# A change to a kernel

A Trainium2 kernel in raw Bass. Each change is traced through the code before it is run; then its result is given, and at the end why.

## The inputs

From the reference program:

~~~python
kernel_name = 'mk_gnn_preln_d4_gnn_r32_6ed1b3'
~~~

The reference program's inputs, by name, type and shape:

~~~text
x: float32 [3125, 128]
src: int32 [50000]
dst: int32 [50000]
edge_attr_128: float32 [50000, 128]
edge_attr_16: float32 [50000, 16]
edge_attr_4: float32 [50000, 4]
L0_gnn_W: float32 [4, 128, 32]
L0_gnn_att_src: float32 [4, 32]
L0_gnn_att_dst: float32 [4, 32]
L0_gnn_bias: float32 [4, 32]
L0_gnn_gamma: float32 [128]
L0_gnn_beta: float32 [128]
L1_gnn_We: float32 [128, 128]
L1_gnn_be: float32 [128]
L1_gnn_W1: float32 [256, 128]
L1_gnn_b1: float32 [128]
L1_gnn_W2: float32 [128, 128]
L1_gnn_b2: float32 [128]
L2_gnn_t_emb: float32 [512]
L2_gnn_c1_w1: float32 [260, 128]
L2_gnn_c1_b1: float32 [128]
L2_gnn_c1_g: float32 [128]
L2_gnn_c1_bt: float32 [128]
L2_gnn_c1_w2: float32 [128, 128]
L2_gnn_c1_b2: float32 [128]
L2_gnn_c2_w1: float32 [260, 128]
L2_gnn_c2_b1: float32 [128]
L2_gnn_c2_g: float32 [128]
L2_gnn_c2_bt: float32 [128]
L2_gnn_c2_w2: float32 [128, 128]
L2_gnn_c2_b2: float32 [128]
L2_gnn_tm_w: float32 [512, 128]
L2_gnn_tm_b: float32 [128]
L2_gnn_n1_g: float32 [128]
L2_gnn_n1_b: float32 [128]
L2_gnn_n2_g: float32 [128]
L2_gnn_n2_b: float32 [128]
L2_gnn_qw: float32 [128, 128]
L2_gnn_qb: float32 [128]
L2_gnn_kw: float32 [128, 128]
L2_gnn_kb: float32 [128]
L2_gnn_vw: float32 [128, 128]
L2_gnn_vb: float32 [128]
L2_gnn_ew: float32 [4, 8]
L2_gnn_eb: float32 [8]
L2_gnn_ow: float32 [128, 128]
L2_gnn_ob: float32 [128]
L2_gnn_an_g: float32 [128]
L2_gnn_an_b: float32 [128]
L3_gnn_W: float32 [128, 128]
L3_gnn_edge_w: float32 [16, 128]
L3_gnn_b: float32 [128]
~~~

## The kernel

This version passes the check below. Parts that the changes do not touch are left out, as marked.

~~~python
import concourse.bass as bass
from concourse import mybir
from contextlib import ExitStack
F32 = mybir.dt.float32
I32 = mybir.dt.int32
U8 = mybir.dt.uint8
ALU = mybir.AluOpType
ACT = mybir.ActivationFunctionType
AX = mybir.AxisListType
N = 3125
E = 50000
D = 128
P = 128
BN = 32
NBUK = -(-N // BN)
TILES = -(-N // P)
NP = TILES * P
NB = NP // BN
EP = 125
# ... lines 20 to 26 stand in the diff
MGROUPS = NB // GB
MSLOTS = NB * CAPS
MW = MG * P
OVER = MSLOTS * P
SLOTS_MIN = (E - CAP + NBUK * (P - 1)) // P
TRIPS = -(-SLOTS_MIN // (RING * GS))
GROUPS = TRIPS * RING
SLOTS = GROUPS * GS
REC = 152
META = 24
TR = 96
CH = 400
NCH = NP // CH
BF16 = mybir.dt.bfloat16
BIG = 1.0e30
EPS = 1e-5
class Chain:
    def __init__(self, eng, sem, base=0):
        self.eng, self.sem, self.base, self.k = eng, sem, base, 0
    def __call__(self, ins):
        self.k += 1
        ins.then_inc(self.sem, 1)
        self.eng.wait_ge(self.sem, self.base + self.k)
class Build:
    def __init__(self, nc, ctx):
        self.nc, self.ctx, self.n = nc, ctx, 0
    def name(self, s):
        self.n += 1
        return f"{s}_{self.n}"
    def sb(self, s, shape, dt=F32, ctx=None):
        return (ctx or self.ctx).enter_context(self.nc.sbuf_tensor(self.name(s), shape, dt))
    def ps(self, s, shape, ctx, dt=F32):
        return ctx.enter_context(self.nc.psum_tensor(self.name(s), shape, dt))
    def sem(self, s):
        self.sems.append(self.nc.alloc_semaphore(self.name(s)))
        return self.sems[-1]
    def dram(self, s, shape, dt=F32):
        return self.nc.dram_tensor(self.name(s), shape, dt, kind="Internal").ap()
def phase(f):
    def run(nc, B, *args, **kw):
        B.sems = []
        f(nc, B, *args, **kw)
        nc.clear_and_free_semaphores(B.sems)
# ... lines 70 to 86 left out
def span(n, size):
    return slice(n * size, (n + 1) * size) if isinstance(n, int) else bass.ds(n * size, size)
def at(start, size):
    return slice(start, start + size) if isinstance(start, int) else bass.ds(start, size)
# ... lines 91 to 98 left out
def constants(nc, B, A, K):
# ... lines 100 to 114 left out
    K.spread = {4: B.sb("spread4", [TR, P], BF16), 8: B.sb("spread8", [TR, 2 * P], BF16)}
# ... lines 116 to 132 left out
    with ExitStack() as ph:
        att = B.sb("att", [P, 2, D], ctx=ph)
        prod = B.sb("prod", [P, 2, D], ctx=ph)
# ... lines 136 to 209 left out
        def _(ve):
# ... lines 211 to 229 left out
            for heads, t in ((4, sp4), (8, sp8)):
                link(nc.vector.tensor_copy(K.spread[heads][:, :], t[:, :, :].rearrange("p h n -> p (h n)")))
            ve.wait_ge(s_w, loads[0])
            w0 = K.w0[:, 0:D]
            for j in range(2):
                link(nc.vector.tensor_tensor(prod[:, j, :], w0, att[:, j, :], ALU.mult))
                link(nc.vector.tensor_reduce(K.w0[:, D + 4 * j:D + 4 * j + 4],
                                             prod[:, j, :].rearrange("p (h f) -> p h f", h=4),
                                             AX.X, ALU.add))
            for t, rows in [(K.ca[0], D), (K.ca[1], D), (K.cb[0], D), (K.cb[1], D),
                            (K.cs[0], TR), (K.cs[1], TR)]:
                t3 = t[:, :].rearrange("p (g k) -> p g k", g=8)
                link(nc.vector.tensor_reduce(gm[0:rows, 0, :], t3, AX.X, ALU.add))
                link(nc.vector.tensor_scalar(gm[0:rows, 1, :], gm[0:rows, 0, :], 1.0 / 16, None, ALU.mult))
                link(nc.vector.tensor_tensor(t3, t3, bc(gm[0:rows, 1, :].unsqueeze(2), [rows, 8, 16]),
# ... lines 245 to 259 left out
def rank_edges(nc, B, A, K):
# ... lines 261 to 270 left out
    with ExitStack() as ph:
# ... lines 272 to 310 left out
        def _(po):
# ... lines 312 to 316 left out
            po.sem_inc(s_add, 1)
# ... lines 318 to 323 left out
        def _(ve):
# ... lines 325 to 333 left out
            nc.vector.tensor_reduce(cnt[:, :], mask[:, :, :], AX.X, ALU.add).then_inc(s_cnt, 1)
# ... lines 335 to 346 left out
            for k in range(4):
                link(nc.vector.tensor_scalar(cmp[:, :], ends[:, :], K.slotid[:, k:k + 1], None, ALU.is_le))
                link(nc.vector.tensor_reduce(sb_f[:, k:k + 1], cmp[:, :], AX.X, ALU.add))
# ... lines 350 to 391 left out
def scatter_records(nc, B, A, K):
    W = 8
# ... lines 394 to 399 left out
    with ExitStack() as ph:
# ... lines 401 to 407 left out
        attr = A["edge_attr_128"].rearrange("(p j) d -> p j d", p=EP)
        @block.sync
        def _(sp):
# ... lines 411 to 413 left out
            with sp.Fori(0, STEPS // 2) as i:
                for g in range(2):
                    sp.wait_ge(s_free, i * 2 + g + 1)
                    sp.dma_start(stage[:, g, :, 0:D], attr[:, bass.ds(i * (2 * W) + g * W, W), :]).then_inc(s_attr[g], 16)
        @block.gpsimd
        def _(po):
            with po.Fori(0, STEPS // 2) as i:
                for g in range(2):
                    po.wait_ge(s_attr[g], i * 16 + 16)
                    po.wait_ge(s_stage, i * 2 + g + 1)
                    po.sem_inc(s_go, 1)
# ... lines 425 to 438 left out
        def _(ve):
# ... lines 440 to 446 left out
            ve.sem_inc(s_free, 2)
            with ve.Fori(0, STEPS // 2) as i:
                for g in range(2):
                    ve.wait_ge(s_done[g], i * (16 * W) + 16 * W)
                    ve.sem_inc(s_free, 1)
@phase
def make_operands(nc, B, A, K, reg):
    G, ng = reg.slots, reg.groups
# ... lines 455 to 460 left out
    with ExitStack() as ph:
# ... lines 462 to 497 left out
        def _(ac):
            with guard(ac):
                ac.sem_inc(s_row, 1)
# ... lines 501 to 511 left out
        def _(ve):
            with guard(ve):
                nc.vector.memset(T[:, :, :], 0.0).then_inc(s_z, 1)
                ve.wait_ge(s_z, 1)
                ve.sem_inc(s_free, 2)
                ve.sem_inc(s_t, 1)
                with ve.Fori(0, ng // 2) as i:
                    for g in range(2):
# ... lines 520 to 534 left out
                        ve.sem_inc(s_free, 1)
@phase
def load_x(nc, B, A, K):
    s_in, s_z, s_tr, s_cp = B.sem("x_loaded"), B.sem("x_padded"), B.sem("x_transposed"), B.sem("x_copied")
    with ExitStack() as ph:
        xn = B.sb("xn", [P, TILES, D], F32, ph)
        ps = [B.ps("ps", [P, P], ph) for _ in range(2)]
# ... lines 542 to 556 left out
        def _(ve):
            nc.vector.memset(xn[:, full, :], 0.0).then_inc(s_z, 1)
            for t in range(TILES):
                ve.wait_ge(s_tr, t + 1)
                nc.vector.tensor_copy(K.X[:, t * P:(t + 1) * P], ps[t % 2][:, :]).then_inc(s_cp, 1)
@phase
def norm_nodes(nc, B, A, K):
    s_tr, s_xc, s_v, s_sd = B.sem("x_transposed"), B.sem("x_copied"), B.sem("stat_chain"), B.sem("deviations")
    s_sq, s_h, s_hb, s_hc = B.sem("roots"), B.sem("normed"), B.sem("h_transposed"), B.sem("h_copied")
    with ExitStack() as ph:
# ... lines 567 to 575 left out
        def _(pe):
            for t in range(TILES):
                if t >= 2:
                    pe.wait_ge(s_xc, t - 1)
                nc.tensor.transpose(psx[t % 2][:, :], K.X[:, t * P:(t + 1) * P], K.ident[:, :]).then_inc(s_tr, 1)
# ... lines 581 to 611 left out
def project_nodes(nc, B, K, pairs, width, table, row=None, scale=1.0):
# ... lines 613 to 615 left out
        ps = [B.ps("ps", [P, 512], ph) for _ in range(2)]
# ... lines 617 to 648 left out
def feature_product(nc, B, K, pairs, consume, steps, act=None):
    s_mm, s_v = B.sem("chunk_product"), B.sem("chunk_chain")
    with ExitStack() as ph:
        ps = [B.ps("ps", [P, 512], ph) for _ in range(2)]
# ... lines 653 to 670 left out
def group_norm(nc, B, K, X, gamma, beta, func, Y):
    s_mm, s_c, s_sq = B.sem("group_mean"), B.sem("centred"), B.sem("squared")
    s_var, s_rt, s_v, s_n, s_y = B.sem("group_var"), B.sem("root"), B.sem("norm_chain"), B.sem("normed"), B.sem("written")
    with ExitStack() as ph:
        sq = B.sb("sq", [P, 2, CH], F32, ph)
        rs = B.sb("rs", [P, 2, CH], F32, ph)
        ps = [B.ps("ps", [P, 512], ph) for _ in range(2)]
# ... lines 678 to 680 left out
        def _(pe):
            for c in range(NCH):
# ... lines 683 to 685 left out
                nc.tensor.matmul(ps[c % 2][:, 0:CH], K.gmean[:, :], X[:, sl], start=True, stop=True).then_inc(s_mm, 1)
# ... lines 687 to 689 left out
        def _(ac):
            for c in range(NCH):
                sl = slice(c * CH, (c + 1) * CH)
                ac.wait_ge(s_c, c + 1)
                nc.scalar.activation(sq[:, c % 2, :], X[:, sl], ACT.Square).then_inc(s_sq, 1)
                ac.wait_ge(s_v, 3 * c + 1)
                nc.scalar.activation(rs[:, c % 2, :], rs[:, c % 2, :], ACT.Sqrt).then_inc(s_rt, 1)
            for c in range(NCH):
                sl = slice(c * CH, (c + 1) * CH)
                ac.wait_ge(s_v, 3 * c + 3)
                nc.scalar.activation(Y[:, sl], X[:, sl], func, bias=beta[:, :], scale=gamma[:, :]).then_inc(s_y, 1)
        @block.vector
        def _(ve):
            link = Chain(ve, s_v)
            for c in range(NCH):
                sl = slice(c * CH, (c + 1) * CH)
                ve.wait_ge(s_mm, c + 1)
                nc.vector.tensor_tensor(X[:, sl], X[:, sl], ps[c % 2][:, 0:CH], ALU.subtract).then_inc(s_c, 1)
# ... lines 708 to 711 left out
                link(nc.vector.tensor_tensor(X[:, sl], X[:, sl], rs[:, c % 2, :], ALU.mult))
# ... lines 713 to 747 left out
def overflow_pass(nc, B, K, kind, gather=None, gw=0, linear=None, lw=0, store=None, tab=None, tw=0, ts=0,
              static=None, gcol=None, btcol=None, MX=None, heads=0, LG=None):
    uses_T = kind not in ("sum", "attr")
    is_max = kind in ("gatmax", "logits")
    NS = 2 if kind in ("gat", "attr", "attn") else 1
    HG = heads // 4 if heads else 0
    W = gw or lw
# ... lines 755 to 763 left out
    with ExitStack() as ph:
        rows = B.sb("rows", [P, RING, GS, W], F32, ph)
        idx = B.sb("idx", [P, RING, GS], I32, ph) if gw else None
        T = B.sb("T", [TR, RING, GS * P], F32, ph) if uses_T else None
        lg = B.sb("lg", [P, RING, GS, 8], F32, ph) if kind == "attn" else None
# ... lines 769 to 774 left out
        mx = B.sb("mx", [P, 2, GS], F32, ph)
        pe1 = B.ps("expanded", [P, GS, D], ph)
        pl = B.ps("edge_logits", [P, GS, 8], ph)
        pt = B.ps("logits_T", [heads, GS * P], ph) if is_max else None
        wT = B.sb("wT", [heads, GS * P], F32, ph) if is_max else None
        s_tt, s_tc = B.sem("logits_transposed"), B.sem("logits_copied")
        pm = [B.ps("spread", [P, GS, P], ph) for _ in range(2)] if is_max else None
        psum = B.ps("sums", [P, GS, 2, BN], ph)
        block = ph.enter_context(nc.Block())
        hv = {"gat": (4, 32), "attn": (8, 16)}.get(kind)
        @block.sync
        def _(sp):
            with overflowed(sp, K):
                with sp.Fori(0, TRIPS) as i:
                    for g in range(RING):
# ... lines 790 to 793 left out
                        else:
                            sp.dma_start(rows[:, g, :, :], linear[:, bass.ds(n * GS, GS), 0:W]).then_inc(s_rows[g], 16)
                        if kind == "attn":
# ... lines 797 to 799 left out
        if gw:
            @block.gpsimd
            def _(po):
                with overflowed(po, K):
                    with po.Fori(0, TRIPS) as i:
                        for g in range(RING):
                            po.wait_ge(s_idx[g], i * 16 + 16)
                            po.sem_inc(s_go, 1)
                            for k in range(GS):
                                nc.gpsimd.indirect_dma_start(
                                    out=rows[:, g, k, :], out_offset=None, in_=gather,
                                    in_offset=bass.IndirectOffsetOnAxis(ap=idx[:, g, k:k + 1], axis=0)).then_inc(s_rows[g], 16)
        @block.tensor
        def _(pe):
            with overflowed(pe, K):
                with pe.Fori(0, TRIPS) as i:
                    for g in range(RING):
# ... lines 817 to 821 left out
                        if kind in ("gat", "attn", "conv", "logits"):
                            wd = tw
                            for k in range(GS):
                                v = bucket(k)
                                o = pe1[:, k, 0:wd] if wd == D else pl[:, k, 0:wd]
                                mm = nc.tensor.matmul(o, T[0:BN, g, k * P:(k + 1) * P], tab[0:BN, bass.ds(v * ts, wd)],
                                                      start=True, stop=kind != "conv", skip_group_check=True)
                                if kind == "conv":
                                    mm = nc.tensor.matmul(o, T[:, g, k * P:(k + 1) * P], static[:, :], start=False,
                                                          stop=True, skip_group_check=True)
                                if kind == "logits":
# ... lines 833 to 835 left out
                        if kind == "prod":
# ... lines 837 to 840 left out
                        if is_max:
                            if kind == "gatmax":
# ... lines 843 to 846 left out
                            for k in range(GS):
                                a = rows[:, g, k, D:D + 4] if kind == "gatmax" else w[:, k, :]
                                mm = nc.tensor.transpose(pt[:, k * P:(k + 1) * P], a, K.ident[:, :])
                            mm.then_inc(s_tt, 1)
                            pe.wait_ge(s_tc, n + 1)
                            for hg in range(HG):
                                nc.tensor.matmul(pm[hg][:, :, :].rearrange("p k e -> p (k e)"),
                                                 K.neg[:, :, :].rearrange("p h n -> p (h n)"), T[:, g, :],
                                                 start=True, stop=False)
                                mm = nc.tensor.matmul(pm[hg][:, :, :].rearrange("p k e -> p (k e)"),
                                                      K.hs32[0:heads, hg, :], wT[:, :], start=False, stop=True)
                            mm.then_inc(s_sum, 1)
                        else:
                            if kind in ("sum", "attr"):
                                pe.wait_ge(s_rows[g], i * row_incs + row_incs)
                            pe.wait_ge(s_val, n + 1)
                            for k in range(GS):
                                src = rows[:, g, k, 0:D] if kind in ("sum", "attr") else m[:, k, :]
                                mm = nc.tensor.matmul(psum[:, k, 0, :], src, oh[:, k, :], start=True, stop=True,
                                                      skip_group_check=True)
                                if NS == 2:
                                    second = K.ones[:, :] if kind == "attr" else w[:, k, 0:hv[0]]
# ... lines 869 to 872 left out
        def _(ac):
            with overflowed(ac, K):
                with ac.Fori(0, TRIPS) as i:
                    for g in range(RING):
                        n = i * RING + g
                        if store is not None:
                            ac.wait_ge(s_rows[g], i * row_incs + row_incs)
                            s0, s1, dram = store
                            ac.dma_start(dram[:, bass.ds(n * GS, GS), :], rows[:, g, :, s0:s1]).then_inc(s_kept[g], 16)
                        if kind in ("gat", "attn"):
                            ac.wait_ge(s_lk, n + 1)
                            nc.scalar.activation(w[:, :, 0:hv[0]], z[:, :, 0:hv[0]], ACT.Exp).then_inc(s_act, 1)
                        if kind == "conv":
# ... lines 886 to 889 left out
                        if is_max:
                            ac.wait_ge(s_tt, n + 1)
                            nc.scalar.copy(wT[:, :], pt[:, :]).then_inc(s_tc, 1)
                        if kind == "logits":
                            ac.wait_ge(s_val, n + 1)
                            ac.dma_start(LG[:, bass.ds(n * GS, GS), :], w[:, :, :]).then_inc(s_lg[g], 16)
        per = {"gatmax": 5, "gat": 7, "sum": 4, "attr": 4, "conv": 19, "logits": 7, "attn": 4, "prod": 4}[kind]
        @block.vector
        def _(ve):
            with overflowed(ve, K):
                nc.vector.memset(psum[:, :, :, :], 0.0).then_inc(s_z, 1)
                ve.wait_ge(s_z, 1)
                ve.sem_inc(s_free, RING)
                with ve.Fori(0, TRIPS) as i:
                    link = Chain(ve, s_v, i * (per * RING))
                    for g in range(RING):
# ... lines 906 to 908 left out
                        if not is_max:
# ... lines 910 to 912 left out
                            if kind in ("sum", "attr"):
                                o.then_inc(s_val, 1)
                        if kind in ("gat", "attn", "conv", "prod", "logits"):
                            ve.wait_ge(s_exp, n + 1)
                        if kind not in ("sum", "attr", "gatmax"):
                            ve.wait_ge(s_rows[g], i * row_incs + row_incs)
                        r = rows[:, g, :, 0:D]
                        if kind == "gat":
                            link(nc.vector.tensor_tensor(w[:, :, 4:8], rows[:, g, :, D:D + 4], pl[:, :, 0:4], ALU.add))
# ... lines 922 to 924 left out
                            ve.sem_inc(s_lk, 1)
                        if kind == "attn":
# ... lines 927 to 929 left out
                        if kind in ("gat", "attn"):
                            ve.wait_ge(s_act, n + 1)
                            h, f = hv
                            for k in range(GS):
                                mm = nc.vector.tensor_tensor(m[:, k, :].rearrange("p (h f) -> p h f", h=h),
                                                             rows[:, g, k, 0:D].rearrange("p (h f) -> p h f", h=h),
                                                             bc(w[:, k, 0:h].unsqueeze(2), [P, h, f]), ALU.mult)
                            mm.then_inc(s_val, 1)
                        if kind == "prod":
                            nc.vector.tensor_tensor(m[:, :, :], r, pe1[:, :, :], ALU.mult).then_inc(s_val, 1)
                        if kind == "logits":
                            link(nc.vector.tensor_tensor(m[:, :, :], r, pe1[:, :, :], ALU.mult))
                            link(nc.vector.tensor_reduce(z[:, :, :].rearrange("p k h -> p (k h)"),
                                                         m[:, :, :].rearrange("p k (h f) -> p (k h) f", h=8), AX.X, ALU.add))
                            nc.vector.tensor_tensor(w[:, :, :], z[:, :, :], pl[:, :, :], ALU.add).then_inc(s_val, 1)
                        if kind == "conv":
                            nc.vector.tensor_tensor(m[:, :, :], r, pe1[:, :, :], ALU.add).then_inc(s_lk, 1)
                            ve.wait_ge(s_act, 2 * n + 1)
                            link(nc.vector.tensor_reduce(y[:, 0, :], sq[:, :, :].rearrange("p k (h f) -> p (k h) f", h=8),
                                                         AX.X, ALU.add))
# ... lines 950 to 952 left out
                            for _ in range(3):
                                link(nc.vector.scalar_tensor_tensor(out=y[:, 2, :], in0=y[:, 1, :], scalar=-0.5,
                                                                    in1=y[:, 0, :], op0=ALU.mult, op1=ALU.mult))
                                link(nc.vector.tensor_tensor(y[:, 2, :], y[:, 2, :], y[:, 1, :], ALU.mult))
                                link(nc.vector.scalar_tensor_tensor(out=y[:, 1, :], in0=y[:, 2, :], scalar=1.5,
                                                                    in1=y[:, 1, :], op0=ALU.add, op1=ALU.mult))
                            link(nc.vector.tensor_tensor(m[:, :, :].rearrange("p k (h f) -> p (k h) f", h=8),
                                                         m[:, :, :].rearrange("p k (h f) -> p (k h) f", h=8),
                                                         bc(y[:, 1, :].unsqueeze(2), [P, GS * 8, 16]), ALU.mult))
                            link(nc.vector.tensor_tensor(m[:, :, :], m[:, :, :], bc(gcol.unsqueeze(1), [P, GS, D]), ALU.mult))
                            link(nc.vector.tensor_tensor(sq[:, :, :], m[:, :, :], bc(btcol.unsqueeze(1), [P, GS, D]), ALU.add))
                            ve.sem_inc(s_lk, 1)
                            ve.wait_ge(s_act, 2 * n + 2)
                            ve.sem_inc(s_val, 1)
                        ve.wait_ge(s_sum, n + 1)
                        if is_max:
                            for hg in range(HG):
                                mm = nc.vector.tensor_reduce(mx[:, hg, :], pm[hg][:, :, :], AX.X, ALU.max)
                            link(mm)
                            for k in range(GS):
                                v = bucket(k)
                                dst = MX[:, :, bass.ds(v, 1)].rearrange("p g a -> p (g a)")
                                link(nc.vector.tensor_tensor(dst, dst, mx[:, 0:HG, k], ALU.max))
                        else:
                            for k in range(GS):
                                v = bucket(k)
                                dst = K.acc[:, 0:NS, bass.ds(v * BN, BN)]
                                link(nc.vector.tensor_tensor(dst, dst, psum[:, k, 0:NS, :], ALU.add))
                        if kind == "logits":
                            ve.wait_ge(s_lg[g], i * 16 + 16)
                        if store is not None:
                            ve.wait_ge(s_kept[g], i * 16 + 16)
                        ve.sem_inc(s_free, 1)
                    assert link.k == per * RING, (kind, link.k)
@phase
def bucket_pass(nc, B, K, kind, gather=None, gw=0, linear=None, lw=0, store=None, tab=None, tw=0, ts=0,
                static=None, gcol=None, btcol=None, MX=None, heads=0, LG=None):
    uses_T = kind not in ("sum", "attr")
    is_max = kind in ("gatmax", "logits")
    soft = kind in ("gat", "attn")
    wide = kind in ("conv", "prod", "logits")
    NS = 2 if kind in ("gat", "attr", "attn") else 1
    HG = heads // 4 if heads else 0
    W = gw or lw
    h = {"gat": 4, "attn": 8}.get(kind, 0)
    rowinc = 16 * MG if gw else 16
    s_idx = [B.sem("indices_read") for _ in range(2)]
    s_t = [B.sem("operand_read") for _ in range(2)]
    s_rows = [B.sem("rows_arrived") for _ in range(2)]
    s_kept = [B.sem("rows_kept") for _ in range(2)]
    s_rfree, s_tfree, s_go = B.sem("rows_free"), B.sem("operand_free"), B.sem("pool_go")
    s_exp, s_efree = B.sem("expanded"), B.sem("expanded_free")
    s_va = B.sem("vector_chain")
    s_sq, s_pre, s_val = B.sem("squared"), B.sem("before_activation"), B.sem("values_ready")
    s_w, s_oh, s_sum, s_done = B.sem("weights_made"), B.sem("onehot_made"), B.sem("summed"), B.sem("sums_kept")
    s_tt, s_tc, s_nt = B.sem("logits_transposed"), B.sem("logits_copied"), B.sem("complement_copied")
    s_spl = B.sem("logits_split")
    s_pm, s_mr, s_lk = B.sem("logits_spread"), B.sem("maxima_taken"), B.sem("logits_kept")
    with ExitStack() as ph:
        rows = B.sb("rows", [P, 2, MG, W], F32, ph)
        idx = B.sb("idx", [P, 2, MG], I32, ph) if gw else None
        T = B.sb("T", [TR, 2, MW], F32, ph) if uses_T else None
        oh = B.sb("oh", [P, 2, MG, BN], F32, ph) if not is_max else None
        nm = 1 if kind == "logits" else 2
        m = B.sb("m", [P, nm, MG, D], F32, ph) if kind in ("gat", "attn", "conv", "prod", "logits") else None
        sq = B.sb("sq", [P, 2, MG, D], F32, ph) if kind == "conv" else None
        y = B.sb("y", [P, 3, MG * 8], F32, ph) if kind == "conv" else None
        w = B.sb("w", [P, 2, MG, 8], F32, ph) if soft or is_max else None
        z = B.sb("z", [P, 2, MG, 8], F32, ph) if soft or kind == "logits" else None
        u = B.sb("u", [P, 2, MG, 4], F32, ph) if kind == "gat" else None
        w3 = B.sb("logit_parts", [P, 2, MG, 3 * heads], BF16, ph) if is_max else None
        rest = B.sb("rest", [P, MG, heads], F32, ph) if is_max else None
        LT = B.sb("logits_and_complement", [TR, 2, MW], BF16, ph) if is_max else None
        mx = B.sb("slot_maxima", [P, 2, HG, MG], F32, ph) if is_max else None
        oh5 = B.sb("bucket_counts", [P, 2, GB, BN], F32, ph) if kind == "attr" else None
        big = [B.ps("expanded", [P, 12, D], ph) for _ in range(2)] if kind in ("conv", "prod") else None
        qe = B.ps("query_and_edge", [P, 4, 512], ph) if kind == "logits" else None
        pl = [B.ps("edge_logits", [P, MG, 8], ph) for _ in range(2)] if soft else None
        pt = B.ps("logits_T", [TR, 512], ph) if is_max else None
        pm = [B.ps("spread", [P, 4, P], ph) for _ in range(3)] if is_max else None
        psum = [B.ps("sums", [P, NS, GB, BN], ph) for _ in range(2)] if not is_max else None
        block = ph.enter_context(nc.Block())
# ... lines 1035 to 1040 stand in the diff
        def _(sp):
            def load(n, g, r):
                sp.wait_ge(s_rfree, n + 1)
                if gw:
                    sp.dma_start(idx[:, g, :], K.reg_m.src[:, span(n, MG)]).then_inc(s_idx[g], 16)
                else:
                    sp.dma_start(rows[:, g, :, :], linear[:, span(n, MG), 0:W]).then_inc(s_rows[g], 16)
                if uses_T:
                    sp.wait_ge(s_tfree, n + 1)
                    sp.dma_start(T[:, g, :], K.reg_m.t[span(n, 1), :, :].rearrange("a r c -> (a r) c")).then_inc(s_t[g], 16)
            pipelined(sp, load, nothing)
        if gw:
            @block.gpsimd
            def _(po):
                def fetch(n, g, r):
                    po.wait_ge(s_idx[g], r * 16 + 16)
                    po.sem_inc(s_go, 1)
                    for k in range(MG):
                        nc.gpsimd.indirect_dma_start(
                            out=rows[:, g, k, :], out_offset=None, in_=gather,
                            in_offset=bass.IndirectOffsetOnAxis(ap=idx[:, g, k:k + 1], axis=0)).then_inc(s_rows[g], 16)
                pipelined(po, fetch, nothing)
        @block.tensor
        def _(pe):
            def expand(n, g, r):
                pe.wait_ge(s_t[g], r * 16 + 16)
                pe.wait_ge(s_efree, n + 1)
                if kind == "conv":
                    pe.wait_ge(s_rows[g], r * rowinc + rowinc)
                    for c in range(0, MG, 4):
                        c1 = min(MG, c + 4)
                        nc.tensor.matmul(big[g][:, c:c1, :].rearrange("p k d -> p (k d)"), K.ident[:, :],
                                         rows[:, g, c:c1, :].rearrange("p k d -> p (k d)"), start=True, stop=True,
                                         skip_group_check=True)
                for k in range(MG):
                    t = T[:, g, k * P:(k + 1) * P]
                    b = n * GB + k // CAPS
                    if kind == "prod":
                        o, a = big[g][:, k, :], static[:, :]
                    elif kind == "conv":
                        o, a = big[g][:, k, :], tab[:, at(b * ts, D)]
                    elif kind == "logits":
                        o, a = qe[:, k // 3, (k % 3) * ts:(k % 3) * ts + ts], tab[:, at(b * ts, ts)]
                    else:
                        o, a, t = pl[g][:, k, :], tab[:, span(b, tw)], t[0:BN, :]
                    mm = nc.tensor.matmul(o, t, a, start=kind != "conv", stop=True, skip_group_check=True)
                mm.then_inc(s_exp, 1)
            def sums(n, g, r):
                if kind in ("sum", "attr"):
                    pe.wait_ge(s_rows[g], r * rowinc + rowinc)
                    pe.wait_ge(s_oh, n + 1)
                else:
                    pe.wait_ge(s_val, n + 1)
                for b in range(GB):
                    for s in range(NS):
                        for j in range(CAPS):
                            k = b * CAPS + j
                            if kind == "attr" and s == 1:
                                if j == 0:
                                    mm = nc.tensor.matmul(psum[g][:, s, b, :], K.ones[:, :], oh5[:, g, b, :],
                                                          start=True, stop=True)
                                continue
                            if s == 0:
                                a = rows[:, g, k, 0:D] if kind in ("sum", "attr") else m[:, g, k, :]
                            else:
                                a = w[:, g, k, 0:h]
                            mm = nc.tensor.matmul(psum[g][0:a.shape[1], s, b, :], a, oh[:, g, k, :],
                                                  start=j == 0, stop=j == CAPS - 1)
                mm.then_inc(s_sum, 1)
            def spread(n, g, r):
# ... lines 1111 to 1118 stand in the diff
                                                  K.identb[:, :], start=True, stop=True, skip_group_check=True)
                        mm.then_inc(s_tt, 1)
                    if u == 0:
# ... lines 1122 to 1128 stand in the diff
                        nc.tensor.matmul(pm[q % 3][:, 0:k1 - k0, :].rearrange("p k e -> p (k e)"),
                                         K.spread[heads][0:64 + 3 * heads, hg * P:(hg + 1) * P],
                                         LT[0:64 + 3 * heads, g, k0 * P:k1 * P], start=True, stop=True).then_inc(s_pm, 1)
            if kind in ("sum", "attr"):
                pipelined(pe, sums_free(pe, sums, s_done), nothing)
            elif kind == "gatmax":
                pipelined(pe, nothing, spread)
            elif kind == "logits":
                pipelined(pe, expand, spread)
            else:
                pipelined(pe, expand, sums_free(pe, sums, s_done))
        @block.scalar
        def _(ac):
            def keep_rows(n, g, r):
                ac.wait_ge(s_rows[g], r * rowinc + rowinc)
                c0, c1, dram = store
                ac.dma_start(dram[:, span(n, MG), :], rows[:, g, :, c0:c1]).then_inc(s_kept[g], 16)
            def complement(n, g, r):
                ac.wait_ge(s_t[g], r * 16 + 16)
                nc.scalar.copy(LT[0:64, g, :], T[0:64, g, :]).then_inc(s_nt, 1)
            def copy_T(n, g, r):
                for u, (k0, k1) in enumerate(units):
                    ac.wait_ge(s_tt, n * NU + u + 1)
                    nc.scalar.copy(LT[64:64 + 3 * heads, g, k0 * P:k1 * P],
                                   pt[64:64 + 3 * heads, 0:(k1 - k0) * P]).then_inc(s_tc, 1)
            def keep_sums(n, g, r):
                ac.wait_ge(s_sum, n + 1)
                if kind in ("gat", "attn"):
                    nc.scalar.copy(K.acc[0:h, 1, span(n, GB * BN)], psum[g][0:h, 1, :, :].rearrange("p b n -> p (b n)"))
                    o = nc.scalar.copy(K.acc[:, 0, span(n, GB * BN)], psum[g][:, 0, :, :].rearrange("p b n -> p (b n)"))
                else:
                    o = nc.scalar.copy(K.acc[:, 0:NS, span(n, GB * BN)],
                                       psum[g][:, :, :, :].rearrange("p s b n -> p s (b n)"))
                o.then_inc(s_done, 1)
            def first(n, g, r):
                if store is not None:
                    keep_rows(n, g, r)
                if kind in ("sum", "attr"):
                    keep_sums(n, g, r)
                if kind == "conv":
                    ac.wait_ge(s_exp, n + 1)
                    nc.scalar.activation(sq[:, g, :, :], big[g][:, 0:MG, :], ACT.Square).then_inc(s_sq, 1)
                if soft:
                    ac.wait_ge(s_pre, n + 1)
                    nc.scalar.activation(w[:, g, :, 0:h], z[:, g, :, 0:h], ACT.Exp).then_inc(s_w, 1)
            def second(n, g, r):
                if kind == "conv":
                    ac.wait_ge(s_pre, n + 1)
                    nc.scalar.activation(m[:, g, :, :], m[:, g, :, :], ACT.Silu).then_inc(s_val, 1)
                if kind == "logits":
                    complement(n, g, r)
                    ac.wait_ge(s_val, n + 1)
                    nc.scalar.copy(LG[:, span(n, MG * 8)], w[:, g, :, :].rearrange("p k h -> p (k h)"))
                    copy_T(n, g, r)
                elif kind == "gatmax":
                    complement(n, g, r)
# ... lines 1185 to 1192 stand in the diff
            ve.sem_inc(s_tfree, 2)
            ve.sem_inc(s_done, 2)
            ve.sem_inc(s_efree, ne)
            ve.sem_inc(s_mr, 3)
            def onehot(n, g):
                ve.wait_ge(s_done, n + 1)
                return nc.vector.tensor_tensor(oh[:, g, :, :], bc(K.iota[:, 0:BN].unsqueeze(1), [P, MG, BN]),
                                               bc(K.reg_m.dls[:, span(n, MG)].unsqueeze(2), [P, MG, BN]), ALU.is_equal)
            def maxima(n, g):
                for u, (k0, k1) in enumerate(units):
                    for hg in range(HG):
                        q = u * HG + hg
                        ve.wait_ge(s_pm, n * (NU * HG) + q + 1)
                        nc.vector.tensor_reduce(mx[:, g, hg, k0:k1], pm[q % 3][:, 0:k1 - k0, :], AX.X, ALU.max).then_inc(s_mr, 1)
                ve.wait_ge(s_mr, n * (NU * HG) + NU * HG + 3)
                nc.vector.tensor_reduce(MX[:, :, span(n, GB)], mx[:, g, :, :].rearrange("p a (b j) -> p a b j", b=GB),
                                        AX.X, ALU.max)
            def split(link, a, g):
                part = lambda j: w3[:, g, :, j * heads:(j + 1) * heads]
                link(nc.vector.tensor_copy(part(0), a))
                link(nc.vector.tensor_tensor(rest[:, :, :], a, part(0), ALU.subtract))
                link(nc.vector.tensor_copy(part(1), rest[:, :, :]))
                link(nc.vector.tensor_tensor(part(2), rest[:, :, :], part(1), ALU.subtract))
                ve.sem_inc(s_spl, 1)
            def first(n, g, r):
                link = Chain(ve, s_va, n * per_a)
                groups = lambda t: t.rearrange("p k (h f) -> p (k h) f", h=8)
                if kind == "sum":
                    onehot(n, g).then_inc(s_oh, 1)
                if kind == "attr":
                    link(onehot(n, g))
                    nc.vector.tensor_reduce(oh5[:, g, :, :], oh[:, g, :, :].rearrange("p (b j) n -> p b n j", b=GB),
                                            AX.X, ALU.add).then_inc(s_oh, 1)
                if kind in ("sum", "attr"):
                    ve.wait_ge(s_sum, n + 1)
                    ve.sem_inc(s_rfree, 1)
                if kind == "gatmax":
                    ve.wait_ge(s_rows[g], r * rowinc + rowinc)
                    split(link, rows[:, g, :, D:D + 4], g)
                    ve.wait_ge(s_kept[g], r * 16 + 16)
                    ve.sem_inc(s_rfree, 1)
                if soft:
                    onehot(n, g)
                    ve.wait_ge(s_exp, n + 1)
                    ve.wait_ge(s_rows[g], r * rowinc + rowinc)
                    if kind == "gat":
                        link(nc.vector.tensor_tensor(u[:, g, :, :], rows[:, g, :, D:D + 4], pl[g][:, :, 0:4], ALU.add))
                        link(nc.vector.scalar_tensor_tensor(out=u[:, g, :, :], in0=u[:, g, :, :], scalar=0.2,
                                                            in1=u[:, g, :, :], op0=ALU.mult, op1=ALU.max))
                        link(nc.vector.tensor_tensor(z[:, g, :, 0:4], u[:, g, :, :], pl[g][:, :, 4:8], ALU.subtract))
                    else:
                        link(nc.vector.tensor_tensor(z[:, g, :, :],
                                                     LG[:, span(n, MG * 8)].rearrange("p (k h) -> p k h", h=8),
                                                     pl[g][:, :, :], ALU.subtract))
                    ve.sem_inc(s_pre, 1)
                    ve.sem_inc(s_efree, 1)
                    ve.sem_inc(s_tfree, 1)
                    ve.wait_ge(s_w, n + 1)
                    link(nc.vector.tensor_tensor(m[:, g, :, :].rearrange("p k (h f) -> p k h f", h=h),
                                                 rows[:, g, :, 0:D].rearrange("p k (h f) -> p k h f", h=h),
                                                 bc(w[:, g, :, 0:h].unsqueeze(3), [P, MG, h, D // h]), ALU.mult))
                    ve.sem_inc(s_val, 1)
                    ve.sem_inc(s_rfree, 1)
                if kind == "prod":
                    onehot(n, g)
                    ve.wait_ge(s_exp, n + 1)
                    ve.wait_ge(s_rows[g], r * rowinc + rowinc)
                    link(nc.vector.tensor_tensor(m[:, g, :, :], rows[:, g, :, :], big[g][:, 0:MG, :], ALU.mult))
                    for s in (s_val, s_efree, s_tfree, s_rfree):
                        ve.sem_inc(s, 1)
# ... lines 1263 to 1278 stand in the diff
                    ve.wait_ge(s_kept[g], r * 16 + 16)
                    ve.sem_inc(s_rfree, 1)
                if kind == "conv":
                    onehot(n, g)
                    ve.wait_ge(s_sq, n + 1)
                    ve.sem_inc(s_rfree, 1)
                    ve.sem_inc(s_tfree, 1)
                    link(nc.vector.tensor_reduce(y[:, 0, :], groups(sq[:, g, :, :]), AX.X, ALU.add))
                    link(nc.vector.tensor_scalar(y[:, 0, :], y[:, 0, :], 1.0 / 16, EPS, ALU.mult, ALU.add))
                    link(nc.vector.tensor_scalar(y[:, 1, :].bitcast(I32), y[:, 0, :].bitcast(I32), -0.5,
                                                 float(0x5f3759df), ALU.mult, ALU.add))
                    for _ in range(3):
                        link(nc.vector.scalar_tensor_tensor(out=y[:, 2, :], in0=y[:, 1, :], scalar=-0.5,
                                                            in1=y[:, 0, :], op0=ALU.mult, op1=ALU.mult))
                        link(nc.vector.tensor_tensor(y[:, 2, :], y[:, 2, :], y[:, 1, :], ALU.mult))
                        link(nc.vector.scalar_tensor_tensor(out=y[:, 1, :], in0=y[:, 2, :], scalar=1.5,
                                                            in1=y[:, 1, :], op0=ALU.add, op1=ALU.mult))
                    link(nc.vector.tensor_tensor(groups(m[:, g, :, :]), groups(big[g][:, 0:MG, :]),
                                                 bc(y[:, 1, :].unsqueeze(2), [P, MG * 8, 16]), ALU.mult))
                    ve.sem_inc(s_efree, 1)
                    link(nc.vector.tensor_tensor(m[:, g, :, :], m[:, g, :, :], bc(gcol.unsqueeze(1), [P, MG, D]), ALU.mult))
                    link(nc.vector.tensor_tensor(m[:, g, :, :], m[:, g, :, :], bc(btcol.unsqueeze(1), [P, MG, D]), ALU.add))
                    ve.sem_inc(s_pre, 1)
                assert link.k == per_a, (kind, link.k)
            def second(n, g, r):
                if is_max:
                    maxima(n, g)
                    ve.sem_inc(s_tfree, 1)
            pipelined(ve, first, second)
def sums_free(eng, sums, s_done):
    def step(n, g, r):
        eng.wait_ge(s_done, n + 1)
        sums(n, g, r)
    return step
def bucket_maxima(nc, B, K, MX, groups, ps, pe):
    for hg in range(groups):
        for h in range(4):
            m = nc.tensor.matmul(ps[hg][:, h * NB:(h + 1) * NB], K.ident[:, 32 * h:32 * h + 32], MX[:, hg, :],
                                 start=True, stop=True, skip_group_check=True)
    return m
@phase
def gat_tables(nc, B, K, T0, MX, tab8, u4):
# ... lines 1321 to 1323 left out
    banks = -(-NB // per)
    with ExitStack() as ph:
# ... lines 1326 to 1328 left out
        ps = [B.ps("ps", [BN, 512], ph)]
# ... lines 1330 to 1336 left out
        def _(pe):
            bucket_maxima(nc, B, K, MX, 1, ps, pe).then_inc(s_mm, 1)
            pe.wait_ge(s_e, 1)
            for c in range(banks):
# ... lines 1341 to 1352 left out
        def _(ve):
# ... lines 1354 to 1366 left out
            for c in range(banks):
# ... lines 1368 to 1371 left out
def attn_table(nc, B, K, MX, tab8):
    s_mm, s_v = B.sem("maxima_spread"), B.sem("table_chain")
    with ExitStack() as ph:
        ps = [B.ps("ps", [BN, 512], ph) for _ in range(2)]
# ... lines 1376 to 1380 left out
        def _(ve):
            ve.wait_ge(s_mm, 1)
            tab = tab8[:, :].rearrange("p (b c) -> p b c", c=8)
            for hg in range(2):
                nc.vector.tensor_copy(tab[:, :, 4 * hg:4 * hg + 4],
                                      ps[hg][:, 0:4 * NB].rearrange("p (h b) -> p b h", h=4)).then_inc(s_v, 1)
            ve.wait_ge(s_v, 2)
@phase
def batch_norm(nc, B, K):
    s_v, s_r = B.sem("stat_chain"), B.sem("root")
    O = K.acc[:, 0, 0:N]
    with ExitStack() as ph:
# ... lines 1393 to 1399 left out
        def _(ve):
            link = Chain(ve, s_v)
            link(nc.vector.tensor_reduce(st[:, 0:1], O, AX.X, ALU.add))
# ... lines 1403 to 1405 left out
            link(nc.vector.tensor_reduce(st[:, 1:2], K.acc[:, 1, 0:N], AX.X, ALU.add))
# ... lines 1407 to 1411 left out
            link(nc.vector.tensor_tensor(K.X[:, 0:N], K.X[:, 0:N], O, ALU.add))
@phase
def store_x(nc, B, K, out):
    s_tr, s_cp, s_st = B.sem("transposed"), B.sem("copied"), B.sem("result_stored")
    with ExitStack() as ph:
        xn = B.sb("xn", [P, TILES, D], F32, ph)
        ps = [B.ps("ps", [P, P], ph) for _ in range(2)]
# ... lines 1419 to 1421 left out
        def _(pe):
            for t in range(TILES):
                if t >= 2:
                    pe.wait_ge(s_cp, t - 1)
                nc.tensor.transpose(ps[t % 2][:, :], K.X[:, t * P:(t + 1) * P], K.ident[:, :]).then_inc(s_tr, 1)
# ... lines 1427 to 1437 left out
def program(nc, A, out, upto=99):
    with ExitStack() as ctx:
        B = Build(nc, ctx)
# ... lines 1441 to 1444 left out
        K.X = B.sb("X", [P, NP])
# ... lines 1446 to 1451 left out
        class Region:
            def __init__(self, over, slots, groups, rec):
                self.over, self.slots, self.groups = over, slots, groups
                self.rec = rec.rearrange("(s p) w -> p s w", p=P)
                self.src = B.dram("sources", [P, slots * groups], I32)
                self.t = B.dram("operands", [groups, TR, slots * P])
                self.dls = B.sb("dst_local", [P, slots * groups])
            def rows(self, width):
                return B.dram("slot_rows", [P, self.slots * self.groups, width])
        K.reg_m = Region(False, MG, MGROUPS, K.rec[0:OVER, :])
# ... lines 1462 to 1465 left out
        def edge_pass(kind, kept=None, LG=None, **kw):
# ... lines 1467 to 1476 left out
        gs = [r.rows(132) for r in (K.reg_m, K.reg_o)]
        project_nodes(nc, B, K, [(K.H, [K.w0[:, :]])], 136, T0)
        with ExitStack() as l0:
# ... lines 1480 to 1484 left out
            edge_pass("gatmax", gather=T0, gw=136, kept=("store", 0, 132, gs), MX=MX, heads=4)
            gat_tables(nc, B, K, T0, MX, tab8, u4)
            edge_pass("gat", kept=("linear", 0, 132, gs), lw=132, tab=tab8, tw=8, ts=8, heads=4)
# ... lines 1488 to 1491 left out
            def spread(sl, ps, link):
# ... lines 1493 to 1500 left out
            feature_product(nc, B, K, [(K.hs32[0:4, 0, :], u4)], spread, 1)
# ... lines 1502 to 1507 left out
        edge_pass("attr", kept=("linear", 0, D, (K.reg_m.rec, K.reg_o.rec)), lw=D)
        with ExitStack() as l1:
# ... lines 1510 to 1523 left out
            def add_out(sl, ps, link):
                link(V.scalar_tensor_tensor(out=K.X[:, sl], in0=ps, scalar=K.c["L1_gnn_b2"][:, :], in1=K.X[:, sl],
# ... lines 1526 to 1534 left out
        for i, c in enumerate(("c1", "c2")):
# ... lines 1536 to 1539 left out
            edge_pass("conv", gather=rows_b, gw=D, tab=flat, tw=D, ts=TW, static=K.cs[i],
# ... lines 1541 to 1556 left out
        vs = [r.rows(D) for r in (K.reg_m, K.reg_o)]
# ... lines 1558 to 1561 left out
        LG = (B.sb("logits", [P, MSLOTS * 8]), K.reg_o.rows(8))
        load_table(nc, B, Q, tab, K.ew, False)
        edge_pass("logits", gather=KV, gw=2 * D, kept=("store", D, 2 * D, vs), MX=MX, heads=8, LG=LG,
                  tab=flat, tw=D, ts=TW, static=K.ew)
        tab8 = B.sb("tab8", [BN, NB * 8])
        attn_table(nc, B, K, MX, tab8)
        edge_pass("attn", kept=("linear", 0, D, vs), lw=D, tab=tab8, tw=8, ts=8, heads=8, LG=LG)
# ... lines 1569 to 1579 left out
        def add_layer(link):
            link(V.tensor_tensor(K.X[:, :], K.X[:, :], K.H[:, :], ALU.add))
            link(V.tensor_tensor(K.X[:, :], K.X[:, :], acc1, ALU.add))
# ... lines 1583 to 1587 left out
        edge_pass("prod", gather=rows_a, gw=D, static=K.w3)
        vector_phase(nc, B, lambda link: link(V.scalar_tensor_tensor(
            out=K.X[:, :], in0=acc0, scalar=K.c["L3_gnn_b"][:, :], in1=K.X[:, :], op0=ALU.add, op1=ALU.add)))
# ... lines 1591 to 1606 left out
~~~

## The check

Each version is built for the chip and then run in the instruction-level simulator with its race detector on. The run must end, and the outputs must be finite and agree with the reference within bounds. A version can fail by a data race, a semaphore race, a deadlock, NaN or inf, wrong values, a read of memory that it has not written, or a refusal by the build. The simulator fills memory that was never written with NaN and refuses most reads of bytes that still belong to an earlier tile. The race detector takes semaphore waits and drains, with what follows from them, as order. Queue order serves between TensorE's matmuls and transposes, except in the row-tile case below; on another engine it does not order a compute instruction's write after an earlier compute instruction's read, whatever the distance. It also counts as data races, when nothing orders them, two engines on one PSUM bank and 32-partition quadrant, reads included; two matmuls from different row tiles of one tiling mode into one bank and quadrant; and two Pool instructions in which different Q7 cores both read or both write the same 16 partitions, the cores being counted from each operand's start partition. A wait on an engine's compute instruction covers its earlier compute instructions. Most reads of SBUF or PSUM bytes last written under another tensor's name are refused, padding included.

## Change 1, to the kernel above

~~~diff
--- before.py
+++ after.py
@@ -20,7 +20,7 @@
 EC = E // EP
 RING = 4
 GS = 4
-CAPS = 5
+CAPS = 3
 CAP = CAPS * P
 GB = 2
 MG = GB * CAPS
@@ -1035,6 +1035,7 @@
         ne = 1 if kind == "logits" else 2
         units = [(k, min(k + 4, MG)) for k in range(0, MG, 4)]
         NU = len(units)
+        k3 = MG // 3 * 3
         def nothing(n, g, r):
             pass
         @block.sync
@@ -1111,8 +1112,7 @@
                 pe.wait_ge(s_spl, n + 1)
                 for u in range(NU + 1):
                     if u < NU:
-                        if not (u == 0 and isinstance(n, int) and n == 0):
-                            pe.wait_ge(s_tc, n * NU + u)
+                        pe.wait_ge(s_tc, n * NU + u + 1)
                         for k in range(*units[u]):
                             j = k - units[u][0]
                             mm = nc.tensor.matmul(pt[64:64 + 3 * heads, j * P:(j + 1) * P], w3[:, g, k, :],
@@ -1122,7 +1122,7 @@
                         pe.wait_ge(s_nt, n + 1)
                         continue
                     k0, k1 = units[u - 1]
-                    pe.wait_ge(s_tc, n * NU + u)
+                    pe.wait_ge(s_tc, n * NU + u + 1)
                     for hg in range(HG):
                         q = (u - 1) * HG + hg
                         pe.wait_ge(s_mr, n * (NU * HG) + q + 1)
@@ -1185,8 +1185,9 @@
                     copy_T(n, g, r)
                 elif kind not in ("sum", "attr"):
                     keep_sums(n, g, r)
+            ac.sem_inc(s_tc, 1)
             pipelined(ac, first, second)
-        per_a = {"conv": 15, "gat": 4, "attn": 2, "prod": 1, "logits": 9, "gatmax": 4, "attr": 1}.get(kind, 0)
+        per_a = {"conv": 15, "gat": 4, "attn": 2, "prod": 1, "logits": 9 if MG % 3 else 7, "gatmax": 4, "attr": 1}.get(kind, 0)
         @block.vector
         def _(ve):
             ve.sem_inc(s_rfree, 2)
@@ -1263,16 +1264,18 @@
                 if kind == "logits":
                     ve.wait_ge(s_exp, n + 1)
                     ve.wait_ge(s_rows[g], r * rowinc + rowinc)
-                    banks = qe[:, 0:3, 0:3 * ts].rearrange("p b (s c) -> p b s c", s=3)
-                    three = lambda t: t.rearrange("p (b s) c -> p b s c", s=3)
-                    link(nc.vector.tensor_tensor(three(m[:, 0, 0:9, :]), three(rows[:, g, 0:9, 0:D]),
-                                                 banks[:, :, :, 0:D], ALU.mult))
-                    link(nc.vector.tensor_tensor(m[:, 0, 9, :], rows[:, g, 9, 0:D], qe[:, 3, 0:D], ALU.mult))
+                    for k0, k1, c in [(0, k3, 3)] + ([(k3, MG, MG - k3)] if k3 < MG else []):
+                        banks = qe[:, k0 // 3:-(-k1 // 3), 0:c * ts].rearrange("p b (s c) -> p b s c", s=c)
+                        slots = lambda t: t.rearrange("p (b s) c -> p b s c", s=c)
+                        link(nc.vector.tensor_tensor(slots(m[:, 0, k0:k1, :]), slots(rows[:, g, k0:k1, 0:D]),
+                                                     banks[:, :, :, 0:D], ALU.mult))
                     link(nc.vector.tensor_reduce(z[:, g, :, :].rearrange("p k h -> p (k h)"), groups(m[:, 0, :, :]),
                                                  AX.X, ALU.add))
-                    link(nc.vector.tensor_tensor(three(w[:, g, 0:9, :]), three(z[:, g, 0:9, :]),
-                                                 banks[:, :, :, D:ts], ALU.add))
-                    link(nc.vector.tensor_tensor(w[:, g, 9, :], z[:, g, 9, :], qe[:, 3, D:ts], ALU.add))
+                    for k0, k1, c in [(0, k3, 3)] + ([(k3, MG, MG - k3)] if k3 < MG else []):
+                        banks = qe[:, k0 // 3:-(-k1 // 3), 0:c * ts].rearrange("p b (s c) -> p b s c", s=c)
+                        slots = lambda t: t.rearrange("p (b s) c -> p b s c", s=c)
+                        link(nc.vector.tensor_tensor(slots(w[:, g, k0:k1, :]), slots(z[:, g, k0:k1, :]),
+                                                     banks[:, :, :, D:ts], ALU.add))
                     ve.sem_inc(s_val, 1)
                     ve.sem_inc(s_efree, 1)
                     split(link, w[:, g, :, :], g)
~~~

### Trace

1. The hunks, in order.
- `CAPS = 3`: CAP 640 to 384, MG 10 to 6, MSLOTS 500 to 300, MW 1280 to 768. MGROUPS stays 100 // 2 = 50. Every `[.., MG, ..]` buffer and `units` change.
- `k3 = MG // 3 * 3` = 6, a Python number.
- `spread`, transposes: the conditional wait on `s_tc` becomes `n * NU + u + 1`, guarding `pt`.
- `spread`, products: the second `s_tc` wait also gains 1, guarding `LT`.
- Scalar engine: `ac.sem_inc(s_tc, 1)` before `pipelined`.
- `per_a` for logits: `9 if MG % 3 else 7`.
- Logits on VectorE: the 9 + 1 split becomes a loop over `(k0, k1, c)`, touching `qe`, `m`, `rows`, `z`, `w`.

2. Derived sizes. NBUK = 98, NB = 100. SLOTS_MIN = (50000 - 384 + 98*127) // 128 = 62062 // 128 = 484, where it was 482. TRIPS = ceil(484/16) = 31 both times, so SLOTS = 496, still under the 512 that four `slotid` columns of 128 partitions can number. OVER = 38400 < 50000, so at least 11600 edges now go through the overflow region. `overflow_pass` adds into `K.acc` and takes the maximum into `MX`, so the edges are not dropped by the printed code. The helpers `overflowed`, `guard` and much of the ranking are left out, so nothing is concluded about them.

3. Is the credit on `s_tc` off by one? Count C = 1 + finished copies. For n = 0, u = 0 the wait is 1, met by the credit with no copy. For n = 0, u = 1 it is 2, one copy. For n = 1, u = 0 with NU = 2 it is 3, two copies, so `pt` has been emptied. For n = 49, u = 1 it is 100, hence 99 copies. The product of unit u - 1 waits `n * NU + u + 1`, meaning n*NU + u copies, which includes that unit. The old thresholds had the same meaning. The credit and the copies sit on the same engine, and the first copy follows `s_tt`, whose transpose follows the credit wait. No wait can be met by a different increment. Kinds without `spread` never wait on `s_tc`. This closes.

4. Does the logits block fit MG = 6? The list is `[(0, 6, 3)]`, since k3 < MG is false. `qe[:, 0:2, 0:3*ts]` covers banks 0 and 1; `expand` writes slot k at `qe[:, k // 3, (k % 3) * ts ...]`, so k = 0..5 fill just those. With ts = D + 8 = 136, inferred from the 8 columns of `w`, 408 floats fit a 512-float bank. The mult and the add each have one PSUM input, `banks`, with the other in SBUF, which the Trainium skill's PSUM page permits. Links: mult 1, reduce 1, add 1, split 4 = 7, equal to `per_a`. The assert holds.

5. Does `conv` still cover its bank rows? `range(0, 6, 4)` gives (0,4) and (4,6), each inside one bank of `big`, and the accumulating matmuls follow with `start=False` on slots 0 to 5. Those columns were set by the identity matmuls. Closed.

6. `spread` also rotates three PSUM tiles, which no hunk touches but whose counts depend on NU. `units` is now [(0,4),(4,6)], so NU = 2. PE waits `pe.wait_ge(s_mr, n * (NU * HG) + q + 1)` and writes `pm[q % 3]`, where q = (u - 1) * HG + hg restarts at 0 for each group. VectorE gives 3 credits, and each reduce of `pm[q % 3]` adds 1. With global number Q = n*NU*HG + q, the wait guarantees reduces 0 .. Q - 3. Is the previous user of `pm[q % 3]` always Q - 3?
At MG = 10, NU*HG was 3 for gatmax and 6 for logits, both multiples of 3, so q % 3 = Q % 3 and the answer was yes. Now it is 2 and 4.

7. By hand for gatmax, HG = 1.
- n = 0: Q = 0 writes `pm[0]`, wait 1; Q = 1 writes `pm[1]`, wait 2.
- n = 1: Q = 2 has q = 0 and writes `pm[0]` again; its wait is `s_mr` >= 3, met by the three credits alone. The reduce of Q = 0 from `pm[0]` is not required.
- n = 25: Q = 50 writes `pm[0]`, wait 51, guaranteeing 48 reduces, Q = 0..47. The last user of `pm[0]` was Q = 48.
- n = 49: Q = 99 writes `pm[1]`, last used at Q = 97, but the wait reaches only Q = 96.
`pm[2]` is never used.

8. Could another wait order it? For spread(1), PE waits `s_spl` >= 2, `s_tc`, `s_nt` >= 2.
- `s_tc` comes from ScalarE copies gated by `s_tt` from PE, with no VectorE reduce involved.
- `s_nt` comes from `complement`, gated by `s_t[1]`. The load of T for n = 1 needs `s_tfree` >= 2, met by its two initial credits.
- `s_spl` comes from `split` in VectorE's `first(1)`. This helps only if `second(0)`, which holds `maxima`, precedes `first(1)`. The body of `pipelined` is left out. The design points to the skewed order first(1), second(0): `w3`, `LT` and `mx` carry two group halves, and `pipelined(pe, expand, spread)` separates the stages. Under that order `s_spl` reaches 2 before maxima(0) starts, so it orders nothing here.
- `s_pm` runs from PE to VectorE, the wrong direction.
Hence the matmul of Q = 2 and the reduce of Q = 0 meet on one `pm` bank with nothing between them. The Trainium skill's PSUM page says TensorE and VectorE on one bank and quadrant at once is a collision, and asks for a semaphore by bank.

9. Logits, HG = 2, four products per group, tiles 0,1,2,0. For n = 1, Q = 4 goes to `pm[0]` with wait 5, guaranteeing reduces 0 and 1. The prior user of `pm[0]` is Q = 3, only one product earlier. The same hole appears later in the program.

10. Could this become a hang instead? The `s_mr` thresholds are met by reduces of earlier products, and VectorE's wait `n * (NU * HG) + NU * HG + 3` equals the credits plus all reduces through that group. Every count is reachable, so no cycle appears.

11. Weighing. The `s_tc` credit, the reshaped logits block and the chain counts hold. The triple rotation fails because 2 and 4 are not multiples of 3, first in the gatmax bucket pass at n = 1. Values could also be damaged, but the missing order comes first. The remaining doubt is the unprinted `pipelined` and the newly exercised overflow path. The forecast is a data race on `pm`.

Verdict before the run: it fails with a data race (chance of passing: 4 in 100).

### Result

The version failed with a data race.

~~~text
PsumBankConflict: PSUM bank conflict (core 0): PE WRITE(spread_258) and the earlier DVE READ(spread_258) both use PSUM bank 1, partitions 0-31, and nothing orders them: the earlier instruction is DVE instruction #1441 and engine PE is only synchronized with DVE instructions through #1440.
Prior Instruction I-2358 : DVE TensorReduce wait:S[logits_spread_246]>=R[DVE_tmp_2355] out=[dt.float32@slot_maxima_256_set:[[12, 128], [1, 4]]] in=[dt.float32@spread_258_set:[[512, 128], [128, 4], [1, 128]]] op=AluOpType.max axis=AxisListType.X  update:S[maxima_taken_247]++1
Current Instruction I-2169 :  PE Matmult wait:S[maxima_taken_247]>=R[PE_tmp_2154] out=[dt.float32@spread_258_set:[[512, 128], [1, 512]]] in=[dt.bfloat16@logits_and_complement_255_set+768:[[1536, 76], [1, 512]], dt.bfloat16@spread4_22_set:[[128, 76], [1, 128]]] start_tensor_calc=True stop_tensor_calc=True tile_size=(128, 128) tile_position=(0, 0)  update:S[logits_spread_246]++1
~~~

## Trying a fix

Step 7 found this. The gatmax matmul reads `LT` at +768, the half g = 1, and writes `spread_258`, `pm[0]`, for Q = 2. Its `maxima_taken_247` wait stops at DVE #1440, while the unordered reader, #1441, reduces the first unit of the half g = 0.

~~~diff
--- before.py
+++ after.py
@@ -1037,4 +1037,5 @@
         NU = len(units)
         k3 = MG // 3 * 3
+        depth = next(d for d in (3, 2, 1) if NU * HG % d == 0)
         def nothing(n, g, r):
             pass
@@ -1127,5 +1128,5 @@
                         q = (u - 1) * HG + hg
                         pe.wait_ge(s_mr, n * (NU * HG) + q + 1)
-                        nc.tensor.matmul(pm[q % 3][:, 0:k1 - k0, :].rearrange("p k e -> p (k e)"),
+                        nc.tensor.matmul(pm[q % depth][:, 0:k1 - k0, :].rearrange("p k e -> p (k e)"),
                                          K.spread[heads][0:64 + 3 * heads, hg * P:(hg + 1) * P],
                                          LT[0:64 + 3 * heads, g, k0 * P:k1 * P], start=True, stop=True).then_inc(s_pm, 1)
@@ -1195,5 +1196,5 @@
             ve.sem_inc(s_done, 2)
             ve.sem_inc(s_efree, ne)
-            ve.sem_inc(s_mr, 3)
+            ve.sem_inc(s_mr, depth)
             def onehot(n, g):
                 ve.wait_ge(s_done, n + 1)
@@ -1205,6 +1206,6 @@
                         q = u * HG + hg
                         ve.wait_ge(s_pm, n * (NU * HG) + q + 1)
-                        nc.vector.tensor_reduce(mx[:, g, hg, k0:k1], pm[q % 3][:, 0:k1 - k0, :], AX.X, ALU.max).then_inc(s_mr, 1)
-                ve.wait_ge(s_mr, n * (NU * HG) + NU * HG + 3)
+                        nc.vector.tensor_reduce(mx[:, g, hg, k0:k1], pm[q % depth][:, 0:k1 - k0, :], AX.X, ALU.max).then_inc(s_mr, 1)
+                ve.wait_ge(s_mr, n * (NU * HG) + NU * HG + depth)
                 nc.vector.tensor_reduce(MX[:, :, span(n, GB)], mx[:, g, :, :].rearrange("p a (b j) -> p a b j", b=GB),
                                         AX.X, ALU.max)
~~~

With 2 and 4 products a group, `depth` is 2 and divides both, so `q % depth` continues across groups. Two credits make each product wait for the reduce of Q - 2, the last user of its tile. The last wait counts the same credits, so no hang follows. PSUM use is unchanged. What may still fail is the overflow path, which now carries edges, or a left-out line that depends on the slot count. Chance of passing: 82 in 100.

The patched version passed the check.

The pass confirms, in the simulator only since the patched version was not run on a chip, that `depth` of 2 cures the race and keeps the change. It gives up the third credit: PE may run two products ahead, and `pm[2]`, still allocated by `range(3)`, stays idle. The first cause errs in "`maxima_taken_247` wait stops at DVE #1440": credits alone meet it; #1440 likely comes from `s_spl`. At this size no pass that rotates `pm` has a `depth` of 3 or 1, so those rotations were not exercised.

## Why change 1 failed

A wait on `s_mr` with three credits covers reduces up to Q - 3, so by itself it protects `pm[q % 3]` only where the tile's last user is Q - 3 or earlier. The index restarts per group while the count runs on, so for this wait alone to order every reuse NU*HG has to be a multiple of 3. `CAPS = 5` gave 3 and 6; `CAPS = 3` gives 2 and 4. On a chip the matmul could overwrite unreduced spread logits, or collide and spoil the read (not run).

The trace in hindsight. The forecast of a data race was right. Step 6 decided it, by comparing the restarting `q % 3` with the running `s_mr` count, and step 7 gave the exact distance. Step 9 is false in its example if the left-out `pipelined` has the skewed order that step 8 supposes: PE then runs expand(2) before spread(1), and expand(2) waits for the T load of n = 2, whose `s_tfree` >= 3 comes only after maxima(0), so Q = 4 is ordered behind the reduce of Q = 3. The reported pair bears out that order. In logits it leaves the hole only at the last group, n = 49, where no later `expand` comes before `spread`; no run showed it, and the patched version closes it, since 4 is a multiple of `depth` = 2. The patched version keeps the `s_tc` credit, the reshaped logits block and `per_a`, so its pass settles those and the overflow-path doubt for the simulator.

To carry over. When a size change alters how many products a group makes, check that the per-group count is still a multiple of the number of rotating PSUM tiles wherever the tile index restarts per group but the semaphore threshold runs on across groups, unless another wait orders the reuse.
